# A change to a kernel

A Trainium2 kernel in raw Bass. Each change is traced through the code before it is run; then its result is given, and at the end why.

## The inputs

From the reference program:

~~~python
kernel_name = 'mk_gnn_preln_d2_gnn_r64_0b1a18'
~~~

The reference program's inputs, by name, type and shape:

~~~text
x: float32 [50000, 128]
src: int32 [12500]
dst: int32 [12500]
edge_attr_128: float32 [12500, 128]
edge_weight: float32 [12500]
L0_gnn_W_weight: float32 [128, 128]
L0_gnn_W_bias: float32 [128]
L1_gnn_W: float32 [4, 128, 128]
L1_gnn_We: float32 [4, 128, 128]
L1_gnn_att_src: float32 [4, 128]
L1_gnn_att_dst: float32 [4, 128]
L1_gnn_att_edge: float32 [4, 128]
L1_gnn_bias: float32 [4, 128]
L1_gnn_ln_gamma: float32 [4, 128]
L1_gnn_ln_beta: float32 [4, 128]
~~~

## The kernel

This version passes the check below. Parts that the changes do not touch are left out, as marked.

~~~python
import concourse.bass as bass
from concourse import mybir
from contextlib import ExitStack
F32 = mybir.dt.float32
I32 = mybir.dt.int32
BF16 = mybir.dt.bfloat16
ALU = mybir.AluOpType
ACT = mybir.ActivationFunctionType
AX = mybir.AxisListType
D = 128
N = 50000
E = 12500
L = 4
P = 125
C = E // P
TC = C + 1
W = D + 2
Q = 4
# ... lines 19 to 21 left out
XS = 12
KS = 3 * Q + 1
CORE = 112
# ... lines 25 to 31 stand in the diff
        ctx.enter_context(nc.allow_non_contiguous_dma(reason="a few hundred single elements, once"))
        def sb(name, shape, dt=F32):
            return ctx.enter_context(nc.sbuf_tensor(name, shape, dt))
        def sem(name):
            return ctx.enter_context(nc.semaphore(name))
        class Signal:
            def __init__(self, name):
                self.s, self.base = sem(name), 0
            def at(self, n):
                return self.s, self.base + n
        signals = {}
        def signal(*names):
            for n in names:
                if n not in signals:
                    signals[n] = Signal(n)
            got = [signals[n] for n in names]
            return got if len(got) > 1 else got[0]
        S = sb("S", [P, C, W])
        T = sb("T", [P, TC, W])
        RB = sb("R", [D, 11272])
        R = RB[0:P]
        X = R[:, 0:XS * Q * D].rearrange("p (c f) -> p c f", f=D)
# ... lines 54 to 63 left out
        YB = sb("Y", [D, NS, Q, D])
        Y = YB[0:P, :, :, :]
        XT = sb("XT", [D, NS, Q * P])
        XB = sb("XB", [P, NS, 2, D])
        EDGE = sb("EDGE", [D, C, 2])
        ident = sb("ident", [D, D])
# ... lines 70 to 76 left out
        KC = sb("KC", [D, 10])
# ... lines 78 to 81 left out
        NRM = sb("NRM", [P, NS, 3, Q])
# ... lines 83 to 100 left out
        DF = sb("DF", [C, P + 2])
# ... lines 102 to 107 left out
        def stream(name, dt=F32, n=C):
            return sb(name, [P, n], dt)
        keep, knext, rep, repN, repC, first, last, pen, penf = (scan(n) for n in (
# ... lines 111 to 122 stand in the diff
        car1 = sb("car1", [C, 2])
        sx = sb("sx", [C, 8])
        stx = sb("stx", [C, 6])
        mvx = sb("mvx", [C, 2])
        banks = [ctx.enter_context(nc.psum_tensor(f"bank{b}", [D, 512], F32)) for b in range(8)]
        def tiles_of(bank):
            return bank[:, :].rearrange("p (a f) -> p a f", a=Q)
# ... lines 130 to 136 stand in the diff
        row_v = row_t.rearrange("(p c) f -> p c f", p=P)
        x1_v = x1_t.rearrange("(p c) f -> p c f", p=P)
        x_v = x.rearrange("(i p r) f -> i p r f", p=P, r=Q)
        out_v = out.rearrange("(i p r) f -> i p r f", p=P, r=Q)
        def dma2(eng, dst_ap, src_ap, s):
            eng.dma_start(dst_ap[0:CORE], src_ap[0:CORE]).then_inc(s, 16)
            eng.dma_start(dst_ap[CORE:P], src_ap[CORE:P]).then_inc(s, 16)
        class Chain:
            def __init__(self, dve, name):
                self.dve, self.done, self.n = dve, signal(name), 0
            def add(self, ins):
                ins.then_inc(self.done.s, 1)
                self.n += 1
            def wait(self):
                self.dve.wait_ge(*self.done.at(self.n))
            def link(self, ins):
                self.add(ins)
                self.wait()
# ... lines 155 to 173 left out
        def gather(pool, to, idx, table, rows, done):
            pool.indirect_dma_start(to, None, table, bass.IndirectOffsetOnAxis(ap=idx, axis=0),
                                    bounds_check=rows - 1, oob_is_err=False).then_inc(done, 16)
        def scatter(pool, table, idx, rows, frm, done):
            pool.indirect_dma_start(table, bass.IndirectOffsetOnAxis(ap=idx, axis=0), frm, None,
                                    bounds_check=rows - 1, oob_is_err=False).then_inc(done, 16)
        def gather_x(pool, to, idx, c0, c1, done):
            for c in range(c0, c1):
                gather(pool, to[:, c, 0:D], idx[:, c:c + 1], x, N, done)
# ... lines 183 to 185 left out
        s_id = sem("identity_ready")
# ... lines 187 to 196 left out
        s_eb = sem("bias_blocks_placed")
# ... lines 198 to 205 stand in the diff
        s_wxk = sem("score_weights_kept")
        s_scan = sem("scan_columns_ready")
        s_tr = sem("columns_transposed")
# ... lines 209 to 216 left out
        Yb = YB[:, :, :, :].rearrange("p s q f -> p (s q f)")
# ... lines 218 to 224 stand in the diff
        bpart = RB[0:1, 2720:2720 + 975].bitcast(BF16).rearrange("p (k l f) -> p k l f", k=3, l=L + 1)
        WC = RB[:, 3700:3700 + L * D].rearrange("p (l f) -> p l f", l=L)
# ... lines 227 to 234 stand in the diff
            @block.sync
            def _(sp):
# ... lines 237 to 241 left out
                sp.dma_start(srcH, src.rearrange("(t j) -> t j", t=C)).then_inc(s_meta, 16)
                sp.dma_start(wE[:, :], ew.rearrange("(t j) -> t j", t=C)).then_inc(s_meta, 16)
                for a, b in ((WR, wg.rearrange("l k j -> k l j")), (WER, we.rearrange("l k j -> k l j")),
                             (W0R, w0), (GC[:, :], gamma.rearrange("l f -> f l")),
                             (BC[:, :], beta.rearrange("l f -> f l")),
                             (brow[:, 0:L, :], bg.unsqueeze(0)), (brow[:, L, :], b0.unsqueeze(0)),
# ... lines 248 to 255 stand in the diff
                    sp.dma_start(BR[k:k + 1, :, :], bpart[:, k, :, :]).then_inc(s_br, 16)
                sp.wait_ge(s_e4, 1)
                sp.wait_ge(s_ebz, 1)
                for a in range(Q):
                    for j in range(3):
                        sp.dma_start(EB[j * Q + a:j * Q + a + 1, a * D:(a + 1) * D],
                                     E4[j + 1:j + 2, :]).then_inc(s_eb, 16)
# ... lines 263 to 269 stand in the diff
            def _(act):
                for n, att in enumerate((att_s, att_d, att_e)):
                    if n:
                        act.wait_ge(s_attf, n)
                    act.dma_start(attb[:, :], att.rearrange("l f -> (l f)").unsqueeze(0)
                                  .broadcast_to([D, L * D])).then_inc(s_att, 16)
                act.wait_ge(s_att, 48)
            @block.gpsimd
            def _(pool):
                z1 = sem("zeros_set")
                nc.gpsimd.memset(ident[:, :], 0.0).then_inc(z1, 1)
# ... lines 281 to 283 left out
                nc.gpsimd.memset(MF[:, :], 1.0).then_inc(z1, 1)
                nc.gpsimd.memset(MB[:, :], 1.0).then_inc(z1, 1)
                pool.wait_ge(z1, 3)
                nc.gpsimd.affine_select(out=ident[:, :], in_=ident[:, :], compare_op=ALU.not_equal,
                                        fill=1.0, base=0, pattern=[[-1, D]], channel_multiplier=1)
                nc.gpsimd.affine_select(out=MF[:, :], in_=MF[:, :], compare_op=ALU.is_gt, fill=0.0,
# ... lines 290 to 309 stand in the diff
                for l in range(L):
                    ins = nc.tensor.matmul(PT[1][:, l:l + 1], brow[:, l, :], ones[0:1, 0:1], start=True, stop=l == 0)
# ... lines 312 to 323 left out
                nc.tensor.transpose(PT[2][:, 0:D], WC[:, 0, :], ident[:, :]).then_inc(s_made, 1)
# ... lines 325 to 330 left out
                nc.tensor.matmul(banks[5][0:C, 16:16 + L], ones[:, 0:C], KCOL, start=True, stop=True).then_inc(s_wx, 1)
# ... lines 332 to 338 stand in the diff
                for l in range(1, L):
                    nc.tensor.transpose(PT[2][:, l * D:(l + 1) * D], XE[:, l, 0:D], ident[:, :])
# ... lines 341 to 345 left out
                nc.tensor.matmul(PT[3][:, 16:26], ones[:, :], GP, start=True, stop=True).then_inc(s_made, 1)
# ... lines 347 to 351 left out
            def _(dve):
                ch = Chain(dve, "setup_chain")
                nc.vector.memset(DH[:, :], NOWHERE).then_inc(s_halo, 1)
# ... lines 355 to 368 stand in the diff
                take.then_inc(s_scan, 1)
                ch.add(nc.vector.tensor_tensor(keep[:, :], cur, DF[:, 0:P], ALU.is_equal))
                ch.add(nc.vector.tensor_tensor(rep[:, :], cur, DF[:, 2:P + 2], ALU.not_equal))
                ch.add(nc.vector.tensor_tensor(knext[:, :], cur, DF[:, 2:P + 2], ALU.is_equal))
                ch.add(nc.vector.tensor_scalar(first[:, :], cur, DF[:, 1:2], None, ALU.is_equal))
                ch.add(nc.vector.tensor_scalar(last[:, :], cur, DF[:, P:P + 1], None, ALU.is_equal))
                ch.wait()
                ch.add(nc.vector.tensor_scalar(pen[:, :], keep[:, :], -1.0, BIG, ALU.add, ALU.mult))
# ... lines 377 to 386 stand in the diff
                                                ALU.mult, ALU.add))
# ... lines 388 to 406 stand in the diff
                ch.link(nc.vector.tensor_reduce(rowm, WR, AX.X, ALU.add))
                ch.link(nc.vector.tensor_scalar(rowm, rowm, 1.0 / D, None, ALU.mult))
                ch.link(nc.vector.tensor_tensor(WC, WR, rowm.unsqueeze(2).broadcast_to([D, L, D]), ALU.subtract))
# ... lines 410 to 424 left out
                ch.wait()
                ch.link(nc.vector.tensor_tensor(KCOL[:, 1:L], SD[:, 1:L, 0], SD[:, 1:L, 1], ALU.add))
                ch.link(nc.vector.tensor_tensor(KCOL[:, 1:L], KCOL[:, 1:L], BC[:, 0:L - 1], ALU.mult))
                nc.vector.tensor_tensor(brow[:, 0:L, :], brow[:, 0:L, :],
                                        bm[:, 0:L].unsqueeze(2).broadcast_to([1, L, D]),
                                        ALU.subtract).then_inc(s_cent, 1)
# ... lines 431 to 438 left out
                for l in range(L):
                    dve.wait_ge(s_made, l + 1)
                    nc.vector.tensor_copy(XE[:, l, D + l:D + l + 1], CCOL[:, l:l + 1])
                    nc.vector.tensor_copy(XE[:, l, 0:D + l], PT[2 + l % 2][:, 0:D + l]).then_inc(s_kept, 1)
# ... lines 443 to 456 left out
                nc.vector.tensor_copy(E4, PT[3][0:L, 128:128 + D]).then_inc(s_e4, 1)
# ... lines 458 to 471 left out
                nc.vector.tensor_scalar(DG[:, :], ident[0:C, 0:C], DF[:, 1:2], None, ALU.mult).then_inc(s_diag, 1)
# ... lines 473 to 475 left out
                nc.vector.tensor_scalar(DG[:, :], ident[0:C, 0:C], DF[:, P:P + 1], None, ALU.mult).then_inc(s_diag, 1)
# ... lines 477 to 481 left out
        class Segments:
# ... lines 483 to 494 left out
            def total(self, o, v):
# ... lines 496 to 498 left out
            def spread(self, o, v, t):
                self.ch.link(nc.vector.tensor_tensor(t, v, rep[:, :], ALU.mult))
                self.spread_masked(o, t)
# ... lines 502 to 514 left out
        def carries(pe, seg, steps):
            for n, (kind, o) in steps:
                pe.wait_ge(*seg.asked.at(n + 1))
                if kind == "total":
                    ins = nc.tensor.matmul(CARRY[0:C, 0:1], MF[:, :], o[:, P - 1:P], start=True, stop=True)
                elif kind == "spread":
                    ins = nc.tensor.matmul(CARRY[0:C, 0:1], MB[:, :], o[:, 0:1], start=True, stop=True)
                else:
                    ins = nc.tensor.matmul(CARRY[0:C, 0:C], ones[0:C, 0:C], DG[:, :], start=True, stop=True)
                ins.then_inc(seg.carried.s, 1)
        s_degm = sem("degree_ready")
        s_degr = sem("degree_root_ready")
        s_cols = sem("degree_columns_ready")
        s_turned = sem("degree_columns_transposed")
# ... lines 529 to 531 left out
        s_aes = sem("edge_term_stored")
        s_aet = sem("edge_term_transposed")
# ... lines 534 to 547 stand in the diff
                segbox.append(seg)
# ... lines 549 to 564 stand in the diff
                                            PT[2 + g % 2][0:P, 0:Q * P].rearrange("p (a e) -> p a e", a=Q),
                                            DS[:, g * Q:(g + 1) * Q].unsqueeze(2).broadcast_to([P, Q, P]),
                                            ALU.is_equal).then_inc(s_mask, 1)
                for g in range(EG):
# ... lines 569 to 574 stand in the diff
                                                    None, ALU.add))
                for l in range(L):
                    seg.total(lg[:, :], AE[:, l, :])
                    ch.link(nc.vector.tensor_tensor(AL[:, l, :], lg[:, :], mx[:, :], ALU.mult))
# ... lines 579 to 588 stand in the diff
                    for a in range(Q):
                        c = g * Q + a
                        ins = nc.tensor.matmul(PT[2 + g % 2][0:P, a * P:(a + 1) * P],
# ... lines 592 to 594 left out
                pe.wait_ge(s_ea, 32)
                def transpose(g):
# ... lines 597 to 602 stand in the diff
                        transpose(g + 1)
                    pe.wait_ge(s_eac, g + 1)
                    if g >= 2:
                        pe.wait_ge(s_aes, g - 1)
                    for a in range(Q):
                        ins = nc.tensor.matmul(PZ[g % 2][0:P, 0, a * L:(a + 1) * L],
                                               XT[:, g % 2, a * P:(a + 1) * P], VE[:, :], start=True, stop=True,
                                               skip_group_check=True)
                    ins.then_inc(s_aep, 1)
                pe.wait_ge(s_aes, EG)
# ... lines 613 to 615 left out
                carries(pe, seg, [(2 + l, ("total", lg[:, :])) for l in range(L)])
            @block.scalar
            def _(act):
# ... lines 619 to 628 stand in the diff
                dma2(sp, m_t, R[:, 0:P * C // 2].bitcast(BF16), s_mst)
                sp.wait_ge(s_mst, 32)
        segbox[0].end()
        def dense(first_group, groups, moves, move, arrive):
# ... lines 633 to 649 left out
            def run(t, ops):
# ... lines 651 to 660 left out
            with nc.Block() as block:
# ... lines 662 to 683 left out
                def _(pe):
# ... lines 685 to 703 left out
                    def last_layer(g):
                        pe.wait_ge(*s_copied.at(g + 1))
                        for a in range(Q):
                            nc.tensor.matmul(last_of(g)[:, a, :], h0(g, a), AC[3], start=a == 0, stop=False,
                                             skip_group_check=True)
                    def add_biases(g):
                        nc.tensor.matmul(LAST[g % 2][0:P, :], SB[:, g % 2, :], EB[:, :], start=False,
                                         stop=True, skip_group_check=True).then_inc(last_done.s, 1)
# ... lines 712 to 730 left out
                def _(act):
                    def normalise1(g):
# ... lines 733 to 735 left out
                        for a in range(2):
                            ins = nc.scalar.activation(Y[:, g % 2, a, :], rows(g)[:, a, :], ACT.Identity,
                                                       bias=nm1[:, g % NS, a:a + 1], scale=rr1[:, g % NS, a:a + 1])
                        ins.then_inc(y1_scalar.s, 1)
                    def normalise2(g):
# ... lines 741 to 743 left out
                        for a in range(2):
                            ins = nc.scalar.activation(Y[:, 2 + g % 2, a, :], rows(g)[:, a, :], ACT.Identity,
                                                       bias=nm2[:, g % NS, a:a + 1], scale=rr2[:, g % NS, a:a + 1])
                        ins.then_inc(y2_scalar.s, 1)
                    def root1(g):
                        act.wait_ge(*var1.at(g + 1))
                        nc.scalar.activation(rt1[:, g % NS, :], mv1[:, g % NS, :, 1], ACT.Sqrt,
                                             bias=epsc[:, 0:1]).then_inc(rooted1.s, 1)
                    def root2(g):
                        act.wait_ge(*var2.at(g + 1))
                        nc.scalar.activation(rt2[:, g % NS, :], mv2[:, g % NS, :, 1], ACT.Sqrt,
                                             bias=epsc[:, 0:1]).then_inc(rooted2.s, 1)
# ... lines 756 to 954 left out
            mixed4.base += 2 * groups
            for sig in (layers_done, normed):
                sig.base += groups * Q
# ... lines 958 to 982 stand in the diff
        STORE = 5
        STORES = NU // STORE
        def conv_layer():
            (counted1, var1, rooted1, inverted1, scaled1, rows1, masked, diag_ready, gathered, copied1, conv_done,
             sloped, leaked, edged, added, beta_added, counted2, var2, rooted2, inverted2, scaled2, rows2, turned2,
             copied2, score_done, score_kept) = signal(
                "counted1", "variance1", "root1", "inverse1", "scale1", "rows1_scalar", "masked", "diagonal_ready",
                "aggregated", "turned1_copied", "conv_done", "slope_ready", "leaky_done", "edge_columns_kept",
# ... lines 991 to 997 stand in the diff
                return buf[:, 2 * n:2 * n + 2, 0:D]
            with nc.Block() as block:
                @block.sync
                def _(sp):
# ... lines 1002 to 1011 left out
                    sp.dma_start(row_v[:, C, :], T[:, C, :]).then_inc(s_x1, 16)
# ... lines 1013 to 1042 left out
                def _(pe):
                    def aggregate(n):
# ... lines 1045 to 1052 left out
                        for a in range(2):
                            o = PT[r][:, (2 + a) * P:(3 + a) * P]
                            nc.tensor.matmul(o, Y[:, r, a, :], MA[:, r, a, :], start=True, stop=False,
                                             skip_group_check=True)
                            ins = nc.tensor.matmul(o, Y[:, r, 2 + a, :], DGB[:, r, a, :], start=False, stop=True,
                                                   skip_group_check=True)
                        ins.then_inc(gathered.s, 1)
                    def conv(n):
# ... lines 1061 to 1063 left out
                        products(PZ[n % NS], XT[:, n % NS, :], W0[:, :], L).then_inc(conv_done.s, 1)
                    def turn2(n):
                        pe.wait_ge(*rows2.at(n + 1))
                        transposes(PT[n % NS], [S[:, 2 * n + a, 0:D] for a in range(2)] +
                                   [T[:, 2 * n + a, 0:D] for a in range(2)]).then_inc(turned2.s, 1)
# ... lines 1069 to 1079 left out
                    nc.tensor.transpose(banks[0][0:C, 0:D], EDGE[:, :, 1], ident[:, :]).then_inc(x_pe.s, 1)
# ... lines 1081 to 1083 left out
                    nc.tensor.matmul(banks[1][:, 0:C], YX[:, :], ident[0:C, 0:C], start=False, stop=True).then_inc(x_pe.s, 1)
# ... lines 1085 to 1088 left out
                    nc.tensor.transpose(banks[3][:, 0:C], T[0:C, C, 0:D], ident[0:C, 0:C]).then_inc(x_pe.s, 1)
# ... lines 1090 to 1092 left out
                def _(act):
                    def root(o, v, ready, done):
                        def op(n):
                            act.wait_ge(*ready.at(n + 1))
                            nc.scalar.activation(o[:, n % NS, :], v[:, n % NS, :, 1], ACT.Sqrt,
                                                 bias=epsc[:, 0:1]).then_inc(done.s, 1)
# ... lines 1099 to 1109 left out
                    def copy1(n):
# ... lines 1111 to 1113 left out
                        nc.scalar.activation(XT[:, n % NS, :], PT[n % NS][:, 0:Q * P], ACT.Copy).then_inc(copied1.s, 1)
                    def slope(n):
                        act.wait_ge(*conv_done.at(n + 1))
                        nc.scalar.mul(Y[:, n % NS, :, :], PZ[n % NS][0:P, :, :], 0.01).then_inc(sloped.s, 1)
# ... lines 1118 to 1128 left out
                    nc.scalar.activation(sx[:, 0:1], mvx[:, 1:2], ACT.Sqrt, bias=epsc[0:C, 0:1]).then_inc(x_act.s, 1)
# ... lines 1130 to 1135 left out
                    nc.scalar.activation(sx[:, 3:4], mvx[:, 1:2], ACT.Sqrt, bias=epsc[0:C, 0:1]).then_inc(x_act.s, 1)
                    act.wait_ge(*x_stage.at(10))
                    nc.scalar.activation(T[0:C, C, 0:D], SLX[:, :], ACT.Relu, bias=sx[:, 5:6],
# ... lines 1139 to 1145 stand in the diff
                            ins = nc.vector.bn_stats(st[:, n % 2, a, :], (S, T)[a // 2][:, 2 * n + a % 2, 0:D])
# ... lines 1147 to 1161 left out
                    def invert(o, v, ready, done):
                        def op(n):
                            dve.wait_ge(*ready.at(n + 1))
                            nc.vector.reciprocal(o[:, n % NS, :], v[:, n % NS, :]).then_inc(done.s, 1)
# ... lines 1166 to 1170 left out
                                                           ALU.mult, ALU.mult).then_inc(done.s, 1)
                        return op
# ... lines 1173 to 1179 stand in the diff
                                                alphaS[:, 2 * n:2 * n + 2].unsqueeze(2).broadcast_to([P, 2, P]),
                                                ALU.mult).then_inc(masked.s, 1)
# ... lines 1182 to 1190 left out
                    def copy2(n):
# ... lines 1192 to 1194 left out
                        nc.vector.tensor_copy(XT[:, n % NS, :], PT[n % NS][:, 0:Q * P]).then_inc(copied2.s, 1)
                    def keep_scores(n):
                        dve.wait_ge(*score_done.at(n + 1))
                        nc.vector.tensor_copy(S[:, 2 * n:2 * n + 2, D:W], PZ[n % NS][0:P, 0:2, 0:2])
                        nc.vector.tensor_copy(T[:, 2 * n:2 * n + 2, D:W], PZ[n % NS][0:P, 2:4, 0:2]).then_inc(score_kept.s, 1)
# ... lines 1200 to 1225 left out
                    nc.vector.reciprocal(sx[:, 4:5], sx[:, 3:4]).then_inc(xs2.s, 1)
# ... lines 1227 to 1239 left out
            x_act.base += 5
            x_pe.base += 5
        conv_layer()
# ... lines 1243 to 1249 stand in the diff
        def attention(l):
# ... lines 1251 to 1254 left out
            with nc.Block() as block:
                @block.vector
                def _(dve):
                    seg = Segments(dve)
# ... lines 1259 to 1281 left out
                    nc.vector.tensor_scalar(ls[:, :], ls[:, :], 0.0, None, ALU.min).then_inc(act_in.s, 1)
# ... lines 1283 to 1290 left out
                    nc.vector.tensor_tensor(tmp[:, :], aself[:, :], repN[:, :], ALU.mult).then_inc(weights_out.s, 1)
# ... lines 1292 to 1298 left out
                def _(pe):
                    nc.tensor.transpose(banks[0][0:C, 0:P], S[:, :, D], ident[0:P, 0:P])
                    nc.tensor.transpose(banks[1][0:C, 0:P], T[:, 0:C, D], ident[0:P, 0:P])
                    nc.tensor.transpose(banks[2][0:C, 0:P], T[:, 0:C, D + 1], ident[0:P, 0:P]).then_inc(columns_in.s, 1)
# ... lines 1303 to 1307 left out
                    nc.tensor.transpose(banks[0][0:P, C:2 * C], tmp[:, :], ident[0:C, 0:C]).then_inc(weights_in.s, 1)
                @block.scalar
                def _(act):
                    act.wait_ge(*act_in.at(1))
                    nc.scalar.activation(alpha[:, :], lg[:, :], ACT.Exp).then_inc(act_out.s, 1)
                    nc.scalar.activation(aself[:, :], ls[:, :], ACT.Exp).then_inc(act_out.s, 1)
# ... lines 1314 to 1331 left out
            with nc.Block() as block:
                @block.sync
                def _(sp):
# ... lines 1335 to 1344 left out
                    else:
                        for i in range(STORES):
                            c0, c1 = 2 * i * STORE, 2 * (i + 1) * STORE
# ... lines 1348 to 1372 left out
                def _(pe):
                    def aggregate(n):
# ... lines 1375 to 1379 left out
                        for a in range(2):
                            o = banks[r][:, a * P:(a + 1) * P]
                            nc.tensor.matmul(o, S[:, 2 * n + a, 0:D], MA[:, r, a, :], start=True, stop=False,
                                             skip_group_check=True)
# ... lines 1384 to 1386 left out
                    def turn(n):
                        r = n % NS
                        if n >= NS:
                            pe.wait_ge(*s_ready.at(n - NS + 1))
                        transposes(banks[4 + r], [S[:, 2 * n + a, 0:D] for a in range(2)]).then_inc(turned.s, 1)
# ... lines 1392 to 1556 left out
~~~

## The check

Each version is built for the chip and then run in the instruction-level simulator with its race detector on. The run must end, and the outputs must be finite and agree with the reference within bounds. A version can fail by a data race, a semaphore race, a deadlock, NaN or inf, wrong values, a read of memory that it has not written, or a refusal by the build. The simulator fills memory that was never written with NaN and refuses most reads of bytes that still belong to an earlier tile.

## Change 1, to the kernel above

~~~diff
--- before.py
+++ after.py
@@ -25,7 +25,7 @@
 EPS = 1e-5
 BIG = 1e30
 NOWHERE = 1 << 23
-SHARES = [52, 12, 12, 12, 12]
+SHARES = [36, 16, 16, 16, 16]
 def gnn_kernel(nc, x, src, dst, ea, ew, w0, b0, wg, we, att_s, att_d, att_e, bg, gamma, beta, out):
     ctx = ExitStack()
     with ctx:
@@ -111,12 +111,11 @@
             "keep", "knext", "rep", "repN", "repC", "first", "last", "pen", "penf"))
         wE, lg, ls, run, mx, tmp, alpha, aself, isq = (scan(n) for n in (
             "wE", "lg", "ls", "run", "mx", "tmp", "alpha", "aself", "isq"))
-        srcI, dstI, repI, repNI = (stream(n, I32, TC) for n in ("srcI", "dstI", "repI", "repNI"))
+        srcI, dstI, repNI = (stream(n, I32, TC) for n in ("srcI", "dstI", "repNI"))
+        rowI = stream("rowI", I32)
         alphaS, aselfS, repNS, DS, WIS = (stream(n) for n in ("alphaS", "aselfS", "repNS", "DS", "WIS"))
         AE = sb("AE", [C, L, P])
         AL = sb("AL", [C, L, P])
-        INFO = sb("INFO", [P, C, 2])
-        INFG = sb("INFG", [P, C, 2])
         st = sb("st", [P, 4, Q, 6])
         epsc = sb("epsc", [P, 1])
         taken = sb("taken", [P, 8])
@@ -130,7 +129,6 @@
         PT, PZ = banks[0:4], [tiles_of(b) for b in banks[4:8]]
         TURN, CONV, LAYERS, LAST = banks[0], tiles_of(banks[1]), (banks[2], banks[3], banks[6], banks[7]), banks[4:6]
         TURNS = [b[0:KS, 0:P] for b in LAST]
-        info_t = nc.dram_tensor("info_t", [N, 2], F32, kind="Internal").ap()
         row_t = nc.dram_tensor("row_t", [P * TC, W], F32, kind="Internal").ap()
         x1_t = nc.dram_tensor("x1_t", [P * TC, D], F32, kind="Internal").ap()
         m_t = nc.dram_tensor("m_t", [P, C * P], BF16, kind="Internal").ap()
@@ -198,8 +196,6 @@
         s_ebz = sem("bias_blocks_cleared")
         s_bc = sem("row_broadcast")
         s_ea = sem("edge_attr_loaded")
-        s_fill = sem("info_filled")
-        s_filled = sem("info_table_filled")
         s_xsrc = sem("x_src_gathered")
         s_xdst = sem("x_dst_gathered")
         s_wx = sem("score_weights_ready")
@@ -218,7 +214,15 @@
         attb = Yb[:, 1408:1408 + L * D]
         brow = Yb[0:1, 0:(L + 1) * D].rearrange("p (l f) -> p l f", l=L + 1)
         bm = Yb[0:1, 700:700 + L + 1]
-        fill = R[:, 0:800].rearrange("p (n k) -> p n k", k=2)
+        srcF = RB[0:C, 7600:7600 + P]
+        VT = RB[0:C, 6700:6700 + D]
+        TAB = RB[0:C, 6830:6830 + D]
+        DIFF = RB[0:C, 6960:6960 + C]
+        SEL3 = R[:, 7100:7100 + 3 * C].rearrange("p (c k) -> p c k", k=3)
+        NLE, SGN, NLT, HIT, DEG = (R[:, c0:c0 + C] for c0 in (7400, 7500, 7730, 7830, 7930))
+        NEG = R[:, 8100:8100 + C]
+        S1 = R[:, 8200:8200 + C]
+        ROOT = R[:, 8300:8300 + C]
         XE = RB[:, 800:800 + L * (D + L)].rearrange("p (l f) -> p l f", l=L)
         brx = RB[0:1, 1400:1400 + (L + 1) * W].rearrange("p (l f) -> p l f", l=L + 1)
         blo = RB[0:1, 2060:2060 + (L + 1) * W].rearrange("p (l f) -> p l f", l=L + 1)
@@ -227,8 +231,7 @@
         WT = RB[:, 4220:4220 + 3 * D].rearrange("p (l f) -> p l f", l=3)
         GSD = RB[:, 4610:4610 + 2 * L].rearrange("p (l f) -> p l f", l=L)
         KCOL = RB[:, 4620:4620 + L]
-        posI = RB[0:C, 4640:4640 + 2 * P].rearrange("p (k e) -> p k e", k=2).bitcast(I32)
-        posF = RB[0:C, 4900:4900 + 3 * P].rearrange("p (k e) -> p k e", k=3)
+        placeI = RB[0:C, 4640:4641].bitcast(I32)
         srcH = RB[0:C, 5300:5300 + P].bitcast(I32)
         hasC = RB[0:C, 5430:5434]
         with nc.Block() as block:
@@ -248,8 +251,6 @@
                              (G3[:, :], gamma[L - 1:L, :].broadcast_to([P, D])),
                              (B3[:, :], beta[L - 1:L, :].broadcast_to([P, D]))):
                     sp.dma_start(a, b).then_inc(s_w, 16)
-                sp.wait_ge(s_fill, 1)
-                dma2(sp, info_t.rearrange("(p n) k -> p n k", p=P), fill, s_filled)
                 dma2(sp, T[:, 0:C, 0:D], ea.rearrange("(c p) f -> p c f", p=P), s_ea)
                 sp.wait_ge(s_bs, 1)
                 for k in range(3):
@@ -263,7 +264,6 @@
                     sp.dma_start(EB[KS - 1:KS, a * D:(a + 1) * D], E4[0:1, :]).then_inc(s_eb, 16)
                 sp.wait_ge(s_eb, 16 * 4 * Q)
                 sp.wait_ge(s_br, 48)
-                sp.wait_ge(s_filled, 32)
             s_att = sem("att_loaded")
             s_attf = sem("att_used")
             @block.scalar
@@ -290,20 +290,24 @@
                                         base=0, pattern=[[1, C]], channel_multiplier=-1)
                 nc.gpsimd.affine_select(out=MB[:, :], in_=MB[:, :], compare_op=ALU.is_gt, fill=0.0,
                                         base=0, pattern=[[-1, C]], channel_multiplier=1)
-                nc.gpsimd.iota(posI[:, 0, :], pattern=[[TC, P]], base=0, channel_multiplier=1)
-                nc.gpsimd.iota(posI[:, 1, :], pattern=[[-TC, P]], base=C, channel_multiplier=C).then_inc(s_id, 1)
+                nc.gpsimd.memset(DIFF, 0.0).then_inc(z1, 1)
+                pool.wait_ge(z1, 4)
+                nc.gpsimd.affine_select(out=DIFF, in_=DIFF, compare_op=ALU.not_equal, fill=1.0, base=0,
+                                        pattern=[[-1, C]], channel_multiplier=1).then_inc(z1, 1)
+                pool.wait_ge(z1, 5)
+                nc.gpsimd.affine_select(out=DIFF, in_=DIFF, compare_op=ALU.not_equal, fill=-1.0, base=1,
+                                        pattern=[[-1, C]], channel_multiplier=1)
+                nc.gpsimd.iota(placeI, pattern=[[1, 1]], base=0, channel_multiplier=1).then_inc(s_id, 1)
             @block.tensor
             def _(pe):
                 def turn(bank, v):
                     return nc.tensor.transpose(bank[0:P, 0:C], v, ident[0:C, 0:C])
                 pe.wait_ge(s_id, 1)
                 pe.wait_ge(s_scan, 1)
-                turn(PT[3], posF[:, 2, :])
+                turn(PT[3], srcF)
                 nc.tensor.transpose(PT[3][0:P, C:2 * C], DF[:, 1:P + 1], ident[0:C, 0:C]).then_inc(s_tr, 1)
                 pe.wait_ge(s_scan, 2)
-                nc.tensor.transpose(banks[4][0:P, 2 * C:3 * C], posF[:, 0, :], ident[0:C, 0:C])
-                nc.tensor.transpose(banks[4][0:P, 3 * C:4 * C], repN[:, :], ident[0:C, 0:C])
-                nc.tensor.transpose(banks[4][0:P, 4 * C:5 * C], rep[:, :], ident[0:C, 0:C]).then_inc(s_tr, 1)
+                nc.tensor.transpose(banks[4][0:P, 0:C], repN[:, :], ident[0:C, 0:C]).then_inc(s_tr, 1)
                 pe.wait_ge(s_w, 144)
                 nc.tensor.transpose(PT[0][:, 0:D], W0R, ident[:, :]).then_inc(s_wT, 1)
                 pe.wait_ge(s_cent, 1)
@@ -332,7 +336,7 @@
                 for l in range(1, L):
                     pe.wait_ge(s_kept, l)
                     if l == 1:
-                        pe.wait_ge(s_tr, 4)
+                        pe.wait_ge(s_tr, 3)
                     nc.tensor.matmul(PT[2 + l % 2][:, 0:D + l], WCX[:, l, 0:D], XE[:, l - 1, 0:D + l], start=True,
                                      stop=True).then_inc(s_made, 1)
                 pe.wait_ge(s_kept, L)
@@ -355,14 +359,12 @@
                 ch.add(nc.vector.memset(dstI[:, :], NOWHERE))
                 ch.add(nc.vector.memset(repNI[:, :], NOWHERE))
                 ch.add(nc.vector.memset(T[:, C, :], 0.0))
-                ch.add(nc.vector.memset(fill[:, :, 0].bitcast(I32), NOWHERE))
                 ch.wait()
-                nc.vector.memset(fill[:, :, 1], 1.0).then_inc(s_fill, 1)
                 dve.wait_ge(s_meta, 80)
                 dve.wait_ge(s_id, 1)
                 ch.add(nc.vector.tensor_copy(DF[:, :], DH[:, :]))
-                ch.add(nc.vector.tensor_copy(posF[:, 2, :], srcH))
-                ch.add(nc.vector.tensor_copy(posF[:, 0:2, :], posI))
+                ch.add(nc.vector.tensor_copy(srcF, srcH))
+                ch.add(nc.vector.tensor_copy(VT[:, P:P + 1], placeI))
                 ch.wait()
                 cur = DF[:, 1:P + 1]
                 take = nc.vector.memset(taken[:, 0:1], 0.0)
@@ -377,10 +379,8 @@
                 ch.add(nc.vector.tensor_scalar(penf[:, :], first[:, :], -1.0, BIG, ALU.add, ALU.mult))
                 ch.link(nc.vector.scalar_tensor_tensor(repC[:, :], rep[:, :], keep[:, 0:1], first[:, :],
                                                        ALU.mult, ALU.mult))
-                ch.add(nc.vector.tensor_tensor(repN[:, :], rep[:, :], repC[:, :], ALU.subtract))
-                ch.add(nc.vector.tensor_tensor(posF[:, 1, :], posF[:, 1, :], repC[:, :], ALU.mult))
+                nc.vector.tensor_tensor(repN[:, :], rep[:, :], repC[:, :], ALU.subtract).then_inc(s_scan, 1)
                 ch.link(nc.vector.tensor_reduce(hasC[:, 0:1], repC[:, :], AX.X, ALU.max))
-                nc.vector.tensor_tensor(posF[:, 0, :], posF[:, 0, :], posF[:, 1, :], ALU.add).then_inc(s_scan, 1)
                 ch.add(nc.vector.tensor_copy(dstI[0:C, C:TC], DH[:, 1:2]))
                 ch.link(nc.vector.tensor_scalar(hasC[:, 1:2], DF[:, 1:2], -float(NOWHERE), None, ALU.add))
                 ch.link(nc.vector.tensor_scalar(hasC[:, 1:2], hasC[:, 1:2], hasC[:, 0:1], float(NOWHERE),
@@ -388,19 +388,17 @@
                 ch.link(nc.vector.tensor_copy(repNI[0:C, C:TC], hasC[:, 1:2]))
                 dve.wait_ge(s_tr, 1)
                 ch.add(nc.vector.tensor_copy(srcI[:, 0:C], PT[3][0:P, 0:C]))
+                ch.add(nc.vector.tensor_scalar(S1, PT[3][0:P, 0:C], 1.0, None, ALU.add))
+                ch.add(nc.vector.tensor_scalar(NEG, PT[3][0:P, 0:C], -1.0, -0.5, ALU.mult, ALU.add))
                 ch.link(nc.vector.tensor_copy(DS[:, :], PT[3][0:P, C:2 * C]))
                 ch.link(nc.vector.tensor_copy(dstI[:, 0:C], DS[:, :]))
                 dve.wait_ge(s_tr, 2)
-                nc.vector.tensor_copy(INFO[:, :, 0].bitcast(I32), banks[4][0:P, 2 * C:3 * C])
-                nc.vector.tensor_copy(repNS[:, :], banks[4][0:P, 3 * C:4 * C]).then_inc(s_tr, 1)
+                nc.vector.tensor_copy(repNS[:, :], banks[4][0:P, 0:C]).then_inc(s_tr, 1)
                 dve.wait_ge(s_tr, 3)
-                nc.vector.tensor_copy(WIS[:, :], banks[4][0:P, 4 * C:5 * C]).then_inc(s_tr, 1)
-                dve.wait_ge(s_tr, 4)
-                for keepers, o in ((WIS, repI), (repNS, repNI)):
-                    ch.link(nc.vector.tensor_scalar(alphaS[:, :], DS[:, :], -float(NOWHERE), None, ALU.add))
-                    ch.link(nc.vector.tensor_tensor(alphaS[:, :], alphaS[:, :], keepers[:, :], ALU.mult))
-                    ch.link(nc.vector.tensor_scalar(alphaS[:, :], alphaS[:, :], float(NOWHERE), None, ALU.add))
-                    ch.link(nc.vector.tensor_copy(o[:, 0:C], alphaS[:, :]))
+                ch.link(nc.vector.tensor_scalar(alphaS[:, :], DS[:, :], -float(NOWHERE), None, ALU.add))
+                ch.link(nc.vector.tensor_tensor(alphaS[:, :], alphaS[:, :], repNS[:, :], ALU.mult))
+                ch.link(nc.vector.tensor_scalar(alphaS[:, :], alphaS[:, :], float(NOWHERE), None, ALU.add))
+                ch.link(nc.vector.tensor_copy(repNI[:, 0:C], alphaS[:, :]))
                 dve.wait_ge(s_w, 144)
                 dve.wait_ge(s_wT, 1)
                 ch.link(nc.vector.tensor_copy(W0[:, :], PT[0][:, 0:D]))
@@ -534,14 +532,28 @@
         s_rowb = sem("targets_broadcast")
         s_mask = sem("masks_made")
         s_mst = sem("masks_stored")
+        s_vt = sem("table_ready")
+        s_tab = sem("table_differenced")
+        s_src = sem("sources_broadcast")
+        s_ge = sem("tiles_compared")
+        s_sel = sem("tiles_selected")
+        s_selc = sem("tiles_copied")
+        s_sgn = sem("less_counted")
+        s_le = sem("up_to_compared")
+        s_cnt = sem("up_to_counted")
+        s_sdeg = sem("source_degree_ready")
+        s_sroot = sem("source_root_ready")
+        SELS = YB[0:P, 0:2, :, :]
+        CMP = YB[0:P, 2, :, :].rearrange("p a f -> p (a f)").bitcast(BF16)[:, 0:2 * Q * P] \
+            .rearrange("p (s a e) -> p s a e", s=2, a=Q)
+        SJ = YB[0:P, 3, :, :]
         EG = C // Q
-        XSRC_EARLY = C // 2
         AES = R[:, 6300:6300 + C * L].rearrange("p (c l) -> p c l", l=L)
         with nc.Block() as block:
             segbox = []
             @block.gpsimd
             def _(pool):
-                gather_x(pool, S, srcI, 0, XSRC_EARLY, s_xsrc)
+                gather_x(pool, S, srcI, 0, C, s_xsrc)
             @block.vector
             def _(dve):
                 seg = Segments(dve)
@@ -549,16 +561,42 @@
                 ch = seg.ch
                 ch.link(nc.vector.memset(lg[:, :], 1.0))
                 seg.total(run[:, :], lg[:, :])
-                nc.vector.tensor_scalar(lg[:, :], run[:, :], 1.0, None, ALU.max).then_inc(s_degm, 1)
+                seg.spread(lg[:, :], run[:, :], tmp[:, :])
+                ch.add(nc.vector.tensor_scalar(VT[:, 0:P], DF[:, 1:P + 1], 1.0, None, ALU.add))
+                ch.add(nc.vector.tensor_copy(VT[:, P + 1:P + 2], keep[:, 0:1]))
+                nc.vector.tensor_copy(VT[:, P + 2:P + 3], lg[:, 0:1]).then_inc(s_degm, 1)
+                ch.wait()
+                nc.vector.memset(car1[:, 1:2], 0.0).then_inc(s_vt, 1)
                 dve.wait_ge(s_degr, 1)
-                nc.vector.reciprocal(mx[:, :], ls[:, :]).then_inc(s_cols, 1)
-                dve.wait_ge(s_cols, 1)
-                seg.spread(isq[:, :], mx[:, :], tmp[:, :])
+                ch.add(nc.vector.reciprocal(isq[:, :], ls[:, :]))
+                ch.link(nc.vector.reciprocal(mx[:, :], lg[:, :]))
                 nc.vector.tensor_tensor(alpha[:, :], isq[:, :], wE[:, :], ALU.mult).then_inc(s_cols, 1)
                 dve.wait_ge(s_turned, 1)
-                ch.add(nc.vector.tensor_copy(INFO[:, :, 1], banks[6][0:P, 0:C]))
-                ch.add(nc.vector.tensor_copy(WIS[:, :], banks[6][0:P, C:2 * C]))
-                ch.link(nc.vector.reciprocal(mx[:, :], lg[:, :]))
+                ch.add(nc.vector.tensor_copy(WIS[:, :], banks[6][0:P, 0:C]))
+                dve.wait_ge(s_tab, 1)
+                nc.vector.tensor_copy(TAB, banks[4][0:C, 0:D]).then_inc(s_tab, 1)
+                def compare_tiles(g):
+                    dve.wait_ge(s_src, g + 1)
+                    if g >= 2:
+                        dve.wait_ge(s_sel, g - 1)
+                    nc.vector.tensor_scalar(XT[0:C, 2 + g % 2, :], PT[g % 2][0:C, 0:Q * P], DF[:, 1:2], None,
+                                            ALU.is_ge).then_inc(s_ge, 1)
+                def count(g):
+                    dve.wait_ge(s_selc, g + 1)
+                    if g >= 2:
+                        dve.wait_ge(s_cnt, g - 1)
+                    nc.vector.tensor_tensor(CMP[:, g % 2, :, :], SELS[:, g % 2, :, 0:P],
+                                            S1[:, g * Q:(g + 1) * Q].unsqueeze(2).broadcast_to([P, Q, P]),
+                                            ALU.is_le).then_inc(s_le, 1)
+                    nc.vector.tensor_copy(SEL3[:, g * Q:(g + 1) * Q, :], SELS[:, g % 2, :, P:P + 3])
+                    dve.wait_ge(s_le, g + 1)
+                    nc.vector.tensor_reduce(NLE[:, g * Q:(g + 1) * Q], CMP[:, g % 2, :, :], AX.X,
+                                            ALU.add).then_inc(s_cnt, 1)
+                for g in range(EG + 2):
+                    if g < EG:
+                        compare_tiles(g)
+                    if g >= 2:
+                        count(g - 2)
                 for g in range(EG):
                     dve.wait_ge(s_rowb, g + 1)
                     nc.vector.tensor_tensor(M[:, g * Q:(g + 1) * Q, :],
@@ -569,6 +607,31 @@
                     dve.wait_ge(s_aep, g + 1)
                     nc.vector.tensor_copy(AES[:, g * Q:(g + 1) * Q, :],
                                           PZ[g % 2][0:P, 0, 0:Q * L].rearrange("p (a l) -> p a l", a=Q)).then_inc(s_aes, 1)
+                dve.wait_ge(s_sgn, EG)
+                dve.wait_ge(s_cnt, EG)
+                ch.link(nc.vector.tensor_scalar(NLT, SGN, -0.5, 0.5 * P, ALU.mult, ALU.add))
+                ch.link(nc.vector.tensor_tensor(DEG, NLE, NLT, ALU.subtract))
+                ch.add(nc.vector.tensor_scalar(HIT, DEG, 0.5, None, ALU.is_ge))
+                ch.link(nc.vector.tensor_scalar(NLT, NLT, 0.5, None, ALU.is_le))
+                ch.link(nc.vector.tensor_tensor(NLT, NLT, HIT, ALU.mult))
+                ch.link(nc.vector.tensor_tensor(NLT, NLT, SEL3[:, :, 1], ALU.mult))
+                ch.link(nc.vector.tensor_tensor(S1, SEL3[:, :, 2], DEG, ALU.subtract))
+                ch.link(nc.vector.tensor_tensor(S1, S1, NLT, ALU.mult))
+                ch.link(nc.vector.tensor_tensor(DEG, DEG, S1, ALU.add))
+                nc.vector.tensor_scalar(DEG, DEG, 1.0, None, ALU.max).then_inc(s_sdeg, 1)
+                ch.link(nc.vector.tensor_scalar(NLE, NLE, -1.0, float(TC), ALU.add, ALU.mult))
+                ch.link(nc.vector.tensor_tensor(NLE, NLE, SEL3[:, :, 0], ALU.add))
+                ch.link(nc.vector.tensor_scalar(SGN, SEL3[:, :, 0], float(TC), float(C), ALU.mult, ALU.add))
+                ch.link(nc.vector.tensor_tensor(SGN, SGN, NLE, ALU.subtract))
+                ch.link(nc.vector.tensor_tensor(SGN, SGN, NLT, ALU.mult))
+                ch.link(nc.vector.tensor_tensor(NLE, NLE, SGN, ALU.add))
+                ch.link(nc.vector.tensor_scalar(NLE, NLE, -float(NOWHERE), None, ALU.add))
+                ch.link(nc.vector.tensor_tensor(NLE, NLE, HIT, ALU.mult))
+                ch.link(nc.vector.tensor_scalar(NLE, NLE, float(NOWHERE), None, ALU.add))
+                ch.link(nc.vector.tensor_copy(rowI[:, :], NLE))
+                dve.wait_ge(s_sroot, 1)
+                ch.link(nc.vector.reciprocal(HIT, ROOT))
+                ch.link(nc.vector.tensor_tensor(alphaS[:, :], WIS[:, :], HIT, ALU.mult))
                 dve.wait_ge(s_aet, 1)
                 for l in range(L):
                     ch.link(nc.vector.tensor_scalar(AE[:, l, :], banks[6][0:C, l * P:(l + 1) * P], KL[:, l:l + 1],
@@ -579,10 +642,36 @@
             @block.tensor
             def _(pe):
                 seg = segbox[0]
-                carries(pe, seg, [(0, ("total", run[:, :])), (1, ("spread", isq[:, :]))])
-                pe.wait_ge(s_cols, 2)
-                nc.tensor.transpose(banks[6][0:P, 0:C], mx[:, :], ident[0:C, 0:C])
-                nc.tensor.transpose(banks[6][0:P, C:2 * C], alpha[:, :], ident[0:C, 0:C]).then_inc(s_turned, 1)
+                carries(pe, seg, [(0, ("total", run[:, :])), (1, ("spread", lg[:, :]))])
+                pe.wait_ge(s_vt, 1)
+                pe.wait_ge(s_degm, 1)
+                nc.tensor.matmul(banks[4][0:C, 0:D], DIFF, VT, start=True, stop=True).then_inc(s_tab, 1)
+                pe.wait_ge(s_cols, 1)
+                nc.tensor.transpose(banks[6][0:P, 0:C], alpha[:, :], ident[0:C, 0:C]).then_inc(s_turned, 1)
+                def broadcast_sources(g):
+                    if g >= 2:
+                        pe.wait_ge(s_ge, g - 1)
+                    for a in range(Q):
+                        c = g * Q + a
+                        ins = nc.tensor.matmul(PT[g % 2][0:C, a * P:(a + 1) * P],
+                                               ident[0:C, c:c + 1].broadcast_to([C, C]), srcF, start=True, stop=True,
+                                               skip_group_check=True)
+                    ins.then_inc(s_src, 1)
+                def select_tiles(g):
+                    pe.wait_ge(s_ge, g + 1)
+                    if g == 0:
+                        pe.wait_ge(s_tab, 2)
+                    if g >= 2:
+                        pe.wait_ge(s_selc, g - 1)
+                    for a in range(Q):
+                        ins = nc.tensor.matmul(PZ[g % 2][0:P, a, :], XT[0:C, 2 + g % 2, a * P:(a + 1) * P], TAB,
+                                               start=True, stop=True, skip_group_check=True)
+                    ins.then_inc(s_sel, 1)
+                for g in range(EG + 1):
+                    if g < EG:
+                        broadcast_sources(g)
+                    if g:
+                        select_tiles(g - 1)
                 for g in range(EG):
                     if g >= 2:
                         pe.wait_ge(s_mask, g - 1)
@@ -597,6 +686,8 @@
                     if g >= 2:
                         pe.wait_ge(s_eac, g - 1)
                     transposes(PT[g % 2], [T[:, g * Q + a, 0:D] for a in range(Q)]).then_inc(s_eaT, 1)
+                pe.wait_ge(s_ge, EG)
+                pe.wait_ge(s_selc, EG)
                 transpose(0)
                 for g in range(EG):
                     if g + 1 < EG:
@@ -619,10 +710,23 @@
                 act.wait_ge(s_degm, 1)
                 nc.scalar.activation(ls[:, :], lg[:, :], ACT.Sqrt).then_inc(s_degr, 1)
                 for g in range(EG):
+                    act.wait_ge(s_sel, g + 1)
+                    if g >= 2:
+                        act.wait_ge(s_cnt, g - 1)
+                    nc.scalar.activation(SELS[:, g % 2, :, :], PZ[g % 2][0:P, :, :], ACT.Copy).then_inc(s_selc, 1)
+                    act.wait_ge(s_selc, g + 1)
+                    for a in range(Q):
+                        ins = nc.scalar.activation(SJ[:, a, 0:P], SELS[:, g % 2, a, 0:P], ACT.Sign,
+                                                   bias=NEG[:, g * Q + a:g * Q + a + 1],
+                                                   accum_out=SGN[:, g * Q + a:g * Q + a + 1])
+                    ins.then_inc(s_sgn, 1)
+                for g in range(EG):
                     act.wait_ge(s_eaT, g + 1)
                     if g >= 2:
                         act.wait_ge(s_aep, g - 1)
                     nc.scalar.activation(XT[:, g % 2, :], PT[g % 2][:, 0:Q * P], ACT.Copy).then_inc(s_eac, 1)
+                act.wait_ge(s_sdeg, 1)
+                nc.scalar.activation(ROOT, DEG, ACT.Sqrt).then_inc(s_sroot, 1)
             @block.sync
             def _(sp):
                 sp.wait_ge(s_mask, EG)
@@ -958,25 +1062,9 @@
             for s in range(XS):
                 loaded[s].base += 32 * ((groups - s + XS - 1) // XS)
                 stored[s].base += 32 * ((groups - s + XS - 1) // XS)
-        s_iscat = sem("info_scattered")
-        s_igat = sem("info_gathered")
         def first_moves(pool, a, b):
-            for m in range(a + XSRC_EARLY, b + XSRC_EARLY):
-                if m < C:
-                    gather_x(pool, S, srcI, m, m + 1, s_xsrc)
-                elif m < 2 * C:
-                    c = m - C
-                    scatter(pool, info_t, repI[:, c:c + 1], N, INFO[:, c, :], s_iscat)
-                elif m < 2 * C + TC:
-                    c = m - 2 * C
-                    gather_x(pool, T, dstI, c, c + 1, s_xdst)
-                else:
-                    c = m - 2 * C - TC
-                    if c == 0:
-                        pool.wait_ge(s_iscat, 16 * C)
-                    gather(pool, INFG[:, c, :], srcI[:, c:c + 1], info_t, N, s_igat)
-        dense(0, SHARES[0], 3 * C + TC - XSRC_EARLY, first_moves,
-              [(s_xsrc, 16 * C), (s_xdst, 16 * TC), (s_igat, 16 * C)])
+            gather_x(pool, T, dstI, a, b, s_xdst)
+        dense(0, SHARES[0], TC, first_moves, [(s_xsrc, 16 * C), (s_xdst, 16 * TC)])
         s_ml = sem("masks_loaded")
         s_x1 = sem("x1_stored")
         s_rows = sem("rows_stored")
@@ -991,7 +1079,6 @@
                 "residual_added", "beta_added", "counted2", "variance2", "root2", "inverse2", "scale2",
                 "rows2_scalar", "turned2", "turned2_copied", "score_ready", "score_kept")
             x_stage, x_act, x_pe = signal("crossing_vector", "crossing_scalar", "crossing_tensor")
-            s_alpha = signal("conv_alpha_ready")
             x1_kept = [signal(f"x1_kept_{k}") for k in range(NS)]
             slots = range(NU + 8)
             def two(buf, n):
@@ -1139,7 +1226,6 @@
                                          scale=sx[:, 4:5]).then_inc(x_act.s, 1)
                 @block.vector
                 def _(dve):
-                    nc.vector.tensor_tensor(alphaS[:, :], WIS[:, :], INFG[:, :, 1], ALU.mult).then_inc(s_alpha.s, 1)
                     def statistics1(n):
                         take_wait(0)
                         for a in range(Q):
@@ -1173,7 +1259,6 @@
                     def mask(n):
                         if n == 0:
                             dve.wait_ge(s_ml, 32)
-                            dve.wait_ge(*s_alpha.at(1))
                         if n >= NS:
                             dve.wait_ge(*gathered.at(n - NS + 1))
                         nc.vector.tensor_tensor(MA[:, n % NS, :, :], M[:, 2 * n:2 * n + 2, :],
@@ -1243,7 +1328,7 @@
         s_refresh = sem("s_refreshed")
         def refresh(pool, a, b):
             for c in range(a, b):
-                gather(pool, S[:, c, :], INFG[:, c, 0:1].bitcast(I32), row_t, P * TC, s_refresh)
+                gather(pool, S[:, c, :], rowI[:, c:c + 1], row_t, P * TC, s_refresh)
         s_out = sem("out_scattered")
         s_xf = sem("crossing_x1_loaded")
         x1_loaded = [sem(f"x1_loaded_{k}") for k in range(5)]
~~~

### Trace

1. The diff in order.
 - SHARES becomes [36,16,16,16,16].
 - repI, INFO, INFG and info_t go; rowI [P,C] int32 comes.
 - s_fill, s_filled, s_iscat, s_igat and s_alpha go.
 - New RB views: VT 6700:6828, TAB 6830:6958, DIFF 6960:7060, SEL3 7100:7400, NLE 7400:7500, SGN 7500:7600, srcF 7600:7725, NLT 7730:7830, HIT 7830:7930, DEG 7930:8030, NEG 8100:8200, S1 8200:8300, ROOT 8300:8400. placeI is at 4640.
 - Pool builds DIFF and placeI with z1 4 and 5.
 - Setup PE turns only repN into banks[4] 0:C; its later wait is `s_tr` 3.
 - Setup DVE makes srcF, VT[:,P], S1, NEG.
 - Second block: eleven semaphores; SELS, CMP and SJ in Y; XT slots 2 and 3; banks 0, 1, 4, 5, 6; Sign with accum_out on ACT; rowI and alphaS computed there; all x-source gathers are issued there.
 - Dense moves are only TC gathers. The alpha product leaves conv_layer, and refresh indexes with rowI.

2. Does the work still total? 36+4*16 = 100, as 52+4*12 = 100. All shares divide by NS if NS is 4. `(groups - s + XS - 1) // XS` for 16 gives 2 for s=0..3 and 1 for s=4..11, total 16; for 36 it gives 3 each. Lines 662 to 683, which divide the moves, are left out. The printed bases handle any count.

3. Space: INFO, INFG and repI free 2004 bytes per partition and rowI takes 400. Do the RB views overlap? AES ends at 6300+400 = 6700, where VT starts. M's store is R[:, 0:6250]. Each new view ends at or before the next. Definitions on lines 54 to 63 and 209 to 216 are left out, so an overlap with an unseen one cannot be excluded.

4. Pool. `pool.wait_ge(z1, 3)`, the selects, memset DIFF to 4, wait, diagonal select to 5, wait, second select. Consecutive Pool instructions are no barrier across cores per the Trainium skill's GPSIMD Engine Reference, but each in-place step here has a wait. First select: k-m=0 gives 1. Second: 1+k-m=0, m=k+1, gives -1. The matmul's out[m] = VT[m]-VT[m-1]. The last select carries no increment, but DIFF is read only in the next block, and the iota behind it raises s_id.

5. Setup counts. s_scan: the `take` memset 1, repN 2. s_tr: PE 1, PE 2, DVE's repNS copy 3. PE waits for 3 at l==1 before reusing PT[3]. PT[3]'s readers (srcI, S1, NEG, DS) are linked before that DVE copy. srcF and placeI's copy are in the chain before `take`. Whether unseen PE lines rewrite banks[4] 0:C before s_tr 3 is not printed.

6. Table contents. VT[:,0:125]=dst+1, column 125 the tile number, 126 keep[:,0], 127 lg[:,0]: all 128 columns are written. `ch.wait()` precedes the s_vt increment, and lg[:,0] raises s_degm; PE waits for both. PE writes banks[4], s_tab 1; DVE copies, s_tab 2; PE's select 0 waits for 2. No reader meets PE in the bank.

7. Pipeline by hand, EG=25.
 - PE: broadcast 0; broadcast 1, select 0 (s_ge 1, s_tab 2); broadcast 2 (s_ge 1), select 1 (s_ge 2); broadcast 3 (s_ge 2), select 2 (s_ge 3, s_selc 1).
 - DVE: compare 0, compare 1, compare 2 (s_src 3, s_sel 1), count 0 (s_selc 1), compare 3 (s_src 4, s_sel 2), count 1.
 - ACT: copy 0, signs; copy 1; copy 2 after s_cnt 1.
 - Middle g=12: compare waits s_sel 11, select s_selc 11, copy s_cnt 11, all produced by g=10.
 - Last: select 24 waits s_ge 25 and s_selc 23; copy 24 waits s_cnt 23; counts 23 and 24 run in the two extra trips.
 No wait points forward, so no cycle.

8. Is SELS[g%2] free for ACT's rewrite? DVE's readers are CMP, waited by s_le, and the SEL3 copy, in front of the reduce that raises s_cnt on a strict FIFO engine. ACT's own Sign of g-2 comes before copy g-1, whose completion is waited by `act.wait_ge(s_selc, g + 1)`. That same kind of wait orders SJ's writes between trips. CMP's slot is protected by `dve.wait_ge(s_cnt, g - 1)`. CMP takes 1000 bf16 of Y slot 2's 1024; the reduce output is fp32, so nothing narrow is accumulated.

9. Buffer handover. Edge transposes into PT[0..1] and edge matmuls into PZ follow `pe.wait_ge(s_ge, EG)` and `s_selc, EG`. Edge copies use XT slots 0 and 1, comparisons 2 and 3. Masks use PT[2..3]. banks[6]: WIS is read before DVE can raise s_aes, which precedes the AE transposes. ACT's wait on s_sdeg follows its edge copies, which DVE's AES loop needs first, so no deadlock.

10. Values. Sum over tiles with first<=src gives the last such tile's row. NLE counts dst+1<=src+1. Sign argument is dst+1-src-0.5, never zero, so SGN=125-2*NLT and `-0.5, 0.5 * P` recovers NLT. With no tile selected, the row is zero, NLE=NLT=125, DEG=0, HIT=0. Integers stay below 2^24, hence exact.

11. A run crossing tiles? If it went past the selected tile, the next tile's first would equal src and be chosen; so it ends there. With NLT=0, hit and keep, DEG becomes SEL3[...,2], the spread total. Row: (NLE-1)*101+tile, or tile*101+100 when crossing. The removed posF gave p + C + C*p = p*101+100, the same. A miss gives NOWHERE, as the fill did, with degree 1.

12. Is mx changed? lg is now the spread degree rather than the running total; at rep entries they agree. Elsewhere AL differs but stays finite; its use is on left-out lines, and the names repN and rep suggest masking. isq = 1/sqrt(spread degree) equals the former spread of the inverse. s_cols has one increment and PE waits for 1.

13. alphaS: WIS is complete through later links, ROOT through s_sroot. Its conv reader is in a later block, so s_alpha's loss leaves nothing open. DEG goes to ACT by s_sdeg and DVE does not touch it after. rowI is written before refresh. car1[:,1:2] serves as a signal target; Segments' body is left out, so its use there is unverified.

14. Weighing: every printed handshake and formula closes. The riskiest access is ACT's rewrite of SELS, closed by `act.wait_ge(s_cnt, g - 1)` with the s_selc wait. What remains is unseen overlap in RB, or accum_out behaviour. The forecast is a pass.

Verdict before the run: it passes the check (chance of passing: 80 in 100).

### Result

The version passed the check. It also gave the right result on a Trainium2 chip.

## Why change 1 passed

A near version failed with a data race:

~~~text
RaceCondition: Single-core race (core 0)
READ(R) without proper synchronization with prior op WRITE(R) which is Activation instruction #155, but this READ is only synchronized with Activation instructions through #154.
Prior Instruction I-2075 : ACT Activation wait:S[source_degree_ready]>=1 out=[dt.float32@R_set+7730:[[11272, 125], [1, 100]]] in=[dt.float32@R_set+7930:[[11272, 125], [1, 100]], 0, 1, 0] func=ActivationFunctionType.Sqrt  update:S[source_root_ready]++1
[cut]
~~~

From that version to this one:

~~~diff
--- before.py
+++ after.py
@@ -223,4 +223,5 @@
         NEG = R[:, 8100:8100 + C]
         S1 = R[:, 8200:8200 + C]
+        ROOT = R[:, 8300:8300 + C]
         XE = RB[:, 800:800 + L * (D + L)].rearrange("p (l f) -> p l f", l=L)
         brx = RB[0:1, 1400:1400 + (L + 1) * W].rearrange("p (l f) -> p l f", l=L + 1)
@@ -630,5 +631,5 @@
                 ch.link(nc.vector.tensor_copy(rowI[:, :], NLE))
                 dve.wait_ge(s_sroot, 1)
-                ch.link(nc.vector.reciprocal(HIT, NLT))
+                ch.link(nc.vector.reciprocal(HIT, ROOT))
                 ch.link(nc.vector.tensor_tensor(alphaS[:, :], WIS[:, :], HIT, ALU.mult))
                 dve.wait_ge(s_aet, 1)
@@ -726,5 +727,5 @@
                     nc.scalar.activation(XT[:, g % 2, :], PT[g % 2][:, 0:Q * P], ACT.Copy).then_inc(s_eac, 1)
                 act.wait_ge(s_sdeg, 1)
-                nc.scalar.activation(NLT, DEG, ACT.Sqrt).then_inc(s_sroot, 1)
+                nc.scalar.activation(ROOT, DEG, ACT.Sqrt).then_inc(s_sroot, 1)
             @block.sync
             def _(sp):
~~~

The easiest place to break is the tail after `nc.vector.tensor_scalar(DEG, DEG, 1.0, None, ALU.max).then_inc(s_sdeg, 1)`. That increment frees ACT for its square root, while DVE goes on to compute rows and still needs the crossing mask in `ch.link(nc.vector.tensor_tensor(SGN, SGN, NLT, ALU.mult))`. DVE waits for ACT only later, at `dve.wait_ge(s_sroot, 1)`.

This version writes `nc.scalar.activation(ROOT, DEG, ACT.Sqrt)` into columns 8300 to 8399, which no other printed view covers. DEG is only read by ACT after the increment, and the reciprocal reads ROOT after `s_sroot`.

The near version wrote the root into NLT. Its message names that write: output at R+7730, which is NLT, input at R+7930, which is DEG, after a wait on `source_degree_ready`. The message does not name the reader. It is likely the `SGN` product, since the reciprocal of NLT stands behind the `s_sroot` wait.

The deciding rule comes from the code and the message, and the Trainium skill's big-picture page agrees: engines run in parallel, and only a semaphore orders one's write against another's read. What a chip does with the near version was not run.

The trace in hindsight. The forecast was right. Step 13 comes nearest: it closes DEG after `s_sdeg` and ROOT through `s_sroot`. It never asks whether ACT's output shares bytes with the mask that DVE still reads, though step 1's list of views holds the answer. Step 14 ranks SELS as riskiest, and its handshake does hold.

Steps 2, 3, 5 and 13 named left-out lines, and step 12 leaned on the names rep and repN for the use of AL. The pass settles, for the check, the RB overlaps, the split of moves, mx and `accum_out`; the chip run also gave the right result.

To carry over. When one engine signals another in the middle of a chain and then continues, list each scratch view it still reads before its next wait for that other engine, and check that the other engine's output shares no bytes with them.
